# A change to a kernel

A Trainium2 kernel in Tile for eight cores. Each change is traced through the code before it is run; then its result is given, and at the end why.

## The inputs

From the reference program:

~~~python
kernel_name = 'mk_xattn_ffn_d1_seqx_r8_c1fb85'
~~~

The reference program's inputs, by name, type and shape, before any split over the cores:

~~~text
x: bfloat16 [32, 64, 128]
ctx_768: bfloat16 [32, 64, 96]
L0_xattn_Wq: bfloat16 [128, 128]
L0_xattn_Wk: bfloat16 [128, 96]
L0_xattn_Wv: bfloat16 [128, 96]
L0_xattn_Wo: bfloat16 [128, 128]
L0_ffn_Wr: bfloat16 [128, 8]
L0_ffn_W1: bfloat16 [8, 128, 512]
L0_ffn_b1: bfloat16 [8, 512]
L0_ffn_W2: bfloat16 [8, 512, 128]
L0_ffn_b2: bfloat16 [8, 128]
~~~

## The kernel

This version passes the check below.

~~~python
import numpy as np
import ml_dtypes
import concourse.bass as bass
from concourse import mybir
BF = mybir.dt.bfloat16
F16 = mybir.dt.float16
F32 = mybir.dt.float32
I32 = mybir.dt.int32
ALU = mybir.AluOpType
ACTF = mybir.ActivationFunctionType
AX = mybir.AxisListType
ET = mybir.EngineType
ROWS = ("core_a", "core_b", "hbm")
E, F, D, H, DK, CAP = 8, 512, 128, 16, 8, 64
SLOTS = E * CAP
STEP = 128
SCALE = float(DK) ** -0.5
SAFE = 1e25
def input_shard_spec():
    return {"x": (ROWS, None, None), "ctx_768": (ROWS, None, None)}
def _consts():
    upper = np.triu(np.ones((128, 128)), 1)
    base = np.tile(np.arange(8) * STEP, (128, 1))
    expand = np.zeros((128, SLOTS))
    for e in range(E):
        expand[e::32, e * CAP : (e + 1) * CAP] = 1
    root = (128 * 1e-5) ** 0.5
    eps = np.full((128, 1), float(ml_dtypes.bfloat16(root / 128)))
    eps[0] += root - eps.sum()
    return np.concatenate([upper, base, expand, eps], 1).astype(ml_dtypes.bfloat16)
def _scalars():
    p = np.arange(128)
    mask = np.stack([(p % 32 // 8 == j) for j in range(4)], 1)
    key = np.stack([STEP * (2 * ch + p // 64) + p % 64 for ch in range(4)], 1)
    e = np.arange(8)
    weight = np.tile(np.concatenate([STEP * e, STEP * (7 - e)]), (128, 1))
    misc = np.stack([p < 64, p >= 64, 64 + p % 64, STEP * p], 1)
    return np.concatenate([mask, key, weight, misc], 1).astype(np.float32)
def kernel(tc, ins, outs):
    nc = tc.nc
    x, ctx, out = ins["x"], ins["ctx_768"], outs[0]
    Wq, Wk, Wv, Wo = (ins["L0_xattn_W" + n] for n in "qkvo")
    Wr, W1, b1, W2, b2 = (ins["L0_ffn_" + n] for n in ("Wr", "W1", "b1", "W2", "b2"))
    V, A, T, G = nc.vector, nc.scalar, nc.tensor, nc.gpsimd
    cst_d = nc.inline_tensor(_consts(), name="cst")
    cf_d = nc.inline_tensor(_scalars(), name="cf")
    with (
        tc.sbuf_pool(name="sb", bufs=1) as sb,
        tc.psum_pool(name="ps", bufs=1) as ps,
        tc.manual_schedule(engines={ET.PE, ET.Activation, ET.DVE, ET.Pool}),
    ):
        def S(shape, dt=BF, name=None):
            return sb.tile(shape, dt, name=name, tag=name)
        banks = [ps.tile([128, 512], F32, name=f"bank{i}", tag=f"bank{i}") for i in range(8)]
        def P(bank, off, shape, name=None):
            n = int(np.prod(shape[1:]))
            v = banks[bank][0 : shape[0], off // 4 : off // 4 + n]
            dims = "abcd"[: len(shape) - 1]
            if len(shape) > 2:
                v = v.rearrange(f"p ({' '.join(dims)}) -> p {' '.join(dims)}", **dict(zip(dims, shape[1:])))
            return v
        def transpose(dst, src, rows=None):
            T.matmul(dst, lhsT=src, rhs=eye[:], start=True, stop=True)
        nc.scalar.preload_act_table_set("natural_log_exp_and_others")
        ct = S([128, 2, 96], BF, "ct")
        eye = S([128, 128], BF, "eye")
        G.memset(eye[:], 0.0)
        G.affine_select(out=eye[:], in_=eye[:], compare_op=ALU.not_equal, fill=1.0, base=0, pattern=[[-1, 128]],
                        channel_multiplier=1)
        xt = S([128, 2, 128], BF, "xt")
        nc.sync.dma_start(out=xt[:], in_=x[:, :, :].flatten_outer_dims().rearrange("(p t) d -> p t d", p=128))
        nc.sync.dma_start(out=ct[:], in_=ctx[:, :, :].flatten_outer_dims().rearrange("(p t) d -> p t d", p=128))
        wq, wk, wv, wo = S([128, 128], BF, "wq"), S([128, 96], BF, "wk"), S([128, 96], BF, "wv"), S([128, 128], BF, "wo")
        wr = S([128, 8], BF, "wr")
        for t, w in ((wk, Wk), (wq, Wq), (wv, Wv), (wo, Wo), (wr, Wr)):
            nc.sync.dma_start(out=t[:], in_=w[:, :])
        w1 = S([128, E, F], BF, "w1")
        nc.sync.dma_start(out=w1[:], in_=W1[:, :, :].rearrange("e d f -> d e f"))
        b1t = S([128, F], BF, "b1t")
        for c in range(4):
            nc.sync.dma_start(out=b1t[32 * c : 32 * c + 8, :], in_=b1[:, :])
        b2t = S([40, D], BF, "b2t")
        for c in range(2):
            nc.sync.dma_start(out=b2t[32 * c : 32 * c + 8, :], in_=b2[:, :])
        w2 = S([128, E, 4, D], BF, "w2")
        nc.sync.dma_start(out=w2[:], in_=W2[:, :, :].rearrange("e (p c) d -> p e c d", c=4))
        cf = S([128, 28], F32, "cf")
        G.dma_start(out=cf[:], in_=cf_d[:, :])
        cst = S([128, 128 + 8 + SLOTS + 1], BF, "cst")
        G.dma_start(out=cst[:], in_=cst_d[:, :])
        epsc = cst[:, 136 + SLOTS : 137 + SLOTS]
        upper, base, expand = cst[:, 0:128], cst[:, 128:136], cst[:, 136 : 136 + SLOTS]
        mask, slotid, weight, misc = cf[:, 0:4], cf[:, 4:8], cf[:, 8:24], cf[:, 24:28]
        iota = S([128, E, CAP], F16, "iota")
        G.iota(iota[:], pattern=[[STEP, E], [1, CAP]], base=0, channel_multiplier=0, allow_small_or_imprecise_dtypes=True)
        ones = S([128, 128], BF, "ones")
        V.memset(ones[:], 1.0)
        eps = S([128, 1], F32, "eps")
        V.memset(eps[:], 1e-5)
        vaug = S([128, 2, H, 2, 9], BF, "vaug")
        V.memset(vaug[:], 0.0)
        for b2_ in range(2):
            V.memset(vaug[64 * b2_ : 64 * b2_ + 64, :, :, b2_, 8:9], 1.0)
        ic = S([128, 2, 128], BF, "ic")
        V.tensor_scalar(out=ic[:, 1], in0=eye[:], scalar1=-1.0 / 128, scalar2=None, op0=ALU.add)
        V.tensor_copy(out=ic[:, 0], in_=eye[:])
        cen = ic[:, 1]
        every = S([128, 8, 2, 128], BF, "every")
        mine = S([128, 2, 128], BF, "mine")
        def warm(n, bank, cols=64, off=0):
            for _ in range(n):
                T.matmul(banks[bank][:, off : off + cols], lhsT=ones[:], rhs=ones[:, 0:cols], start=True, stop=True)
        def warm64(n, bank, cols=128, off=256):
            for _ in range(n):
                for k in range(2):
                    T.matmul(banks[bank][64 * k : 64 * k + 64, off : off + cols], lhsT=ones[:, 0:64], rhs=ones[:, 0:cols],
                             start=True, stop=True, tile_position=(0, 64 * k))
        xTp, cTp = P(0, 0, [128, 2, 128]), P(1, 0, [96, 2, 128])
        wkTp, wqTp, wvTp = P(2, 0, [96, 128]), P(3, 0, [128, 128]), P(7, 1024, [96, 128])
        xcp, kp, qp, rbc, vp = P(0, 0, [128, 2, 128]), P(4, 0, [128, 256]), P(5, 0, [128, 256]), P(6, 0, [128, 256]), P(7, 0, [128, 2, 128])
        sp = [P(g, 0, [128, 2, 4, 64]) for g in range(4)]
        xT = S([128, 2, 128], BF, "xT")
        xc = S([128, 4, 2, 32], BF, "xc")
        cT = S([96, 4, 2, 32], BF, "cT")
        wqT, wkT, wvT = S([128, 128], BF, "wqT"), S([96, 128], BF, "wkT"), S([96, 128], BF, "wvT")
        kT = S([128, 256], BF, "kT")
        km = S([128, 4, 256], BF, "km")
        rb = S([128, 256], BF, "rb")
        qT = S([128, 256], BF, "qT")
        st = S([128, 2, 6], F32, "st")
        mv = S([128, 2, 2], F32, "mv")
        rstd = S([128, 2], F32, "rstd")
        rstd16 = S([128, 2], BF, "rstd16")
        PT = S([128, 4, 2, 4, 64], BF, "PT")
        warm(33, 7)
        for t in range(2):
            V.bn_stats(out=st[:, t, :], in_=xt[:, t, :])
            transpose(xTp[:, t, :], xt[:, t, :])
        for t in range(2):
            V.bn_aggr(out=mv[:, t, :], in_=st[:, t, :])
        A.copy(out=xT[:], in_=xTp[:])
        warm(4, 7)
        for t in range(2):
            transpose(cTp[:, t, :], ct[:, t, :])
        A.activation(out=rstd[:], in_=mv[:, :, 1], func=ACTF.Ln, bias=eps[:])
        A.activation(out=rstd16[:], in_=rstd[:], func=ACTF.Exp, scale=-0.5)
        A.copy(out=cT[:], in_=cTp[:].rearrange("d t (b q) -> d b t q", b=4))
        warm(1, 7)
        transpose(wkTp[:], wk[:])
        T.matmul(xcp[:].rearrange("d t k -> d (t k)"), lhsT=cen, rhs=xT[:].rearrange("d t k -> d (t k)"), start=True, stop=True)
        V.tensor_copy(out=wkT[:], in_=wkTp[:])
        transpose(wqTp[:], wq[:])
        A.copy(out=xc[:], in_=xcp[:].rearrange("d t (b q) -> d b t q", b=4))
        V.tensor_copy(out=wqT[:], in_=wqTp[:])
        for t in range(2):
            T.matmul(rbc[:].rearrange("d (b t q) -> d t b q", b=4, t=2)[:, t], lhsT=rstd16[:, t : t + 1].to_broadcast([128, 128]),
                     rhs=eye[:].rearrange("k (b q) -> k b q", b=4), start=True, stop=True)
        V.tensor_copy(out=rb[:], in_=rbc[:])
        T.matmul(kp[:], lhsT=wkT[:], rhs=cT[:].rearrange("d b t q -> d (b t q)"), start=True, stop=True)
        warm(1, 7)
        T.matmul(qp[:], lhsT=wqT[:], rhs=xc[:].rearrange("d b t q -> d (b t q)"), start=True, stop=True)
        transpose(wvTp[:], wv[:])
        A.copy(out=kT[:], in_=kp[:])
        V.tensor_tensor(out=qT[:], in0=qp[:], in1=rb[:], op=ALU.mult)
        A.activation(out=km[:, 2, :], in_=kp[:], func=ACTF.Copy, scale=mask[:, 2:3])
        G.tensor_tensor(out=km[:, 3, :], in0=kT[:], in1=mask[:, 3:4].to_broadcast([128, 256]), op=ALU.mult)
        for j in range(2):
            V.tensor_scalar(out=km[:, j, :], in0=kT[:], scalar1=mask[:, j : j + 1], scalar2=None, op0=ALU.mult)
        A.copy(out=wvT[:], in_=wvTp[:])
        warm(11, 0)
        eye16 = S([128, 128], F16, "eye16")
        G.tensor_copy(out=eye16[:], in_=eye[:])
        for j in (2, 0, 3, 1):
            for bp in range(2):
                for b2_ in range(2):
                    cs = slice(128 * bp + 64 * b2_, 128 * bp + 64 * b2_ + 64)
                    for g in range(4):
                        r = slice(32 * g, 32 * g + 32)
                        T.matmul(sp[g][64 * b2_ : 64 * b2_ + 64, bp, j], lhsT=km[r, j, cs], rhs=qT[r, cs],
                                 start=True, stop=True, tile_position=(32 * g, 64 * b2_))
        for p in range(2):
            T.matmul(vp[:, p, :], lhsT=cT[:, 2 * p : 2 * p + 2].rearrange("d b t q -> d (b t q)"), rhs=wvT[:],
                     start=True, stop=True)
        for g in range(4):
            A.activation(out=PT[:, g], in_=sp[g], func=ACTF.Exp, scale=SCALE)
        for b2_ in range(2):
            r = slice(64 * b2_, 64 * b2_ + 64)
            V.tensor_copy(out=vaug[r, :, :, b2_, 0:8], in_=vp[r].rearrange("k b (h d) -> k b h d", h=H))
        warm64(4, 5)
        woP, rp, wop = P(6, 0, [128, 256]), P(6, 1024, [128, 8]), P(7, 0, [128, 8])
        T.matmul(woP[:], lhsT=wo[:], rhs=ic[:].rearrange("k a o -> k (a o)"), start=True, stop=True)
        T.matmul(rp, lhsT=cen, rhs=wr[:], start=True, stop=True)
        wrh = S([128, 2, 8], BF, "wrh")
        V.tensor_copy(out=wrh[:, 0, :], in_=rp)
        V.tensor_tensor(out=wrh[:, 1, :], in0=rp, in1=wrh[:, 0, :], op=ALU.subtract)
        wox = S([128, 256], BF, "wox")
        V.tensor_copy(out=wox[:], in_=woP[:])
        wowr = S([128, 8], BF, "wowr")
        po = [P(b, 0, [128, n, 2, 9]) for b, n in ((4, 8), (5, 4), (6, 4))]
        oTp = [P(2 + i, 0, [128, 128]) for i in range(2)]
        o = S([128, 2, H, 8], BF, "o")
        rden = S([128, H, 2], F32, "rden")
        cum, lg = P(7, 0, [128, 2, 8]), P(0, 0, [128, 2, 8])
        x1c = [P(1, 0, [128, 129]), P(4, 0, [128, 129])]
        def acc(out, lhsT, rhs, start, stop=False, pos=None):
            kw = {} if pos is None else {"tile_position": pos}
            T.matmul(out, lhsT=lhsT, rhs=rhs, start=start, stop=stop, skip_group_check=True, **kw)
        def o_transpose(hh):
            for b2_ in range(2):
                T.matmul(oTp[b2_][64 * hh : 64 * hh + 64], lhsT=o[:, b2_, 8 * hh : 8 * hh + 8].rearrange("q h d -> q (h d)"),
                         rhs=eye[:], start=True, stop=True, tile_position=(0, 64 * hh))
        def pv(g):
            p = po[max(0, g - 1)]
            for j in range(4):
                h = 4 * g + j
                for bp in range(2):
                    T.matmul(p[64 * bp : 64 * bp + 64, h % (8 if g < 2 else 4)].rearrange("q b d -> q (b d)"), lhsT=PT[:, g, bp, j, :],
                             rhs=vaug[:, bp, h].rearrange("k b d -> k (b d)"), start=True, stop=True,
                             tile_position=(0, 64 * bp))
        def normalise(h0, h1):
            hs, p = slice(h0, h1), po[max(0, h0 // 4 - 1)]
            V.reciprocal(out=rden[:, hs], in_=p[:, :, :, 8])
            V.tensor_tensor(out=o[:, :, hs].rearrange("q b h d -> q h b d"), in0=p[:, :, :, 0:8],
                            in1=rden[:, hs].unsqueeze(3).to_broadcast([128, h1 - h0, 2, 8]), op=ALU.mult)
        pv(0)
        pv(1)
        normalise(0, 8)
        warm64(7, 5)
        pv(2)
        normalise(8, 12)
        T.matmul(wop, lhsT=wo[:], rhs=wrh[:, 0, :], start=True, stop=False)
        T.matmul(wop, lhsT=wo[:], rhs=wrh[:, 1, :], start=False, stop=True)
        pv(3)
        normalise(12, 16)
        V.tensor_copy(out=wowr[:], in_=wop)
        o_transpose(0)
        warm64(10, 2)
        o_transpose(1)
        for t in range(2):
            acc(lg[:, t, :], xT[:, t, :], wrh[:, 0, :], t == 0)
            acc(lg[:, t, :], xT[:, t, :], wrh[:, 1, :], False)
        for t in range(2):
            acc(x1c[t][:, 0:128], xT[:, t, :], ic[:, 1], True)
            acc(x1c[t][:, 128:129], ones[:], epsc, False)
            acc(cum[:, t, :], eye[:], base, t == 0)
        bad = S([128, 32], BF, "bad")
        rok = S([128, 2, 32], F32, "rok")
        rd = rden[:].rearrange("p h b -> p (h b)")
        G.tensor_scalar(out=rok[:, 0], in0=rd, scalar1=1.0 / SAFE, scalar2=-512.0, op0=ALU.is_ge, op1=ALU.mult)
        G.tensor_scalar(out=rok[:, 1], in0=rd, scalar1=SAFE, scalar2=None, op0=ALU.is_le)
        G.tensor_tensor(out=rok[:, 0], in0=rok[:, 0], in1=rok[:, 1], op=ALU.mult)
        G.tensor_scalar(out=bad[:, 0:32], in0=rok[:, 0], scalar1=512.0, scalar2=None, op0=ALU.add)
        oT = S([128, 2, 2, 2, 32], BF, "oT")
        def o_evac():
            for b2_, cp in ((0, A.copy), (1, V.tensor_copy)):
                cp(out=oT[:, :, :, b2_, :].rearrange("i t b q -> i b t q"),
                   in_=oTp[b2_].rearrange("i (b t q) -> i b t q", b=2, t=2))
        o_evac()
        def oTt(t):
            return oT[:, t].rearrange("i b c q -> i (b c q)")
        for t in range(2):
            acc(lg[:, t, :], oTt(t), wowr[:], False, True)
        for t in range(2):
            acc(x1c[t][:, 0:128], oTt(t), wox[:, 128:256], False, True)
        yp = P(6, 0, [128, 2, 128])
        for t in range(2):
            acc(yp[:, t], xT[:, t, :], ic[:, 0], t == 0)
            acc(yp[:, t], oTt(t), wox[:, 0:128], False)
        warm(8, 5, 128, 256)
        mx = S([128, 2], F32, "mx")
        V.tensor_reduce(out=mx[:], in_=lg[:], axis=AX.X, op=ALU.max)
        oh = S([128, 2, 8], BF, "oh")
        V.tensor_tensor(out=oh[:], in0=lg[:], in1=mx[:].unsqueeze(2).to_broadcast([128, 2, 8]), op=ALU.is_equal)
        cnt = P(6, 1024, [128, 8])
        for t in range(2):
            acc(cnt, ones[:], oh[:, t, :], False, t == 1)
        acc(P(6, 1056, [128, 32]), ones[:], bad[:], False, True)
        acc(cum[:, 0, :], upper, oh[:, 0, :], False, True)
        acc(cum[:, 1, :], ones[:], oh[:, 0, :], False)
        acc(cum[:, 1, :], upper, oh[:, 1, :], False, True)
        dlt = S([128, 2, 8], F32, "dlt")
        V.tensor_tensor(out=dlt[:], in0=lg[:], in1=mx[:].unsqueeze(2).to_broadcast([128, 2, 8]), op=ALU.subtract)
        ssq = S([128, 2], F32, "ssq")
        sqs = S([128, 2, 129], BF, "sqs")
        xl = S([128, 2, 128], BF, "xl")
        key = S([128, 2], F32, "key")
        scr = S([128, 2, 8], F32, "scr")
        rstd2 = S([128, 2], F32, "rstd2")
        for t in range(2):
            A.activation(out=sqs[:, t], in_=x1c[t], func=ACTF.Square, scale=128.0 ** -0.5, accum_out=ssq[:, t : t + 1])
        A.activation(out=rstd2[:], in_=ssq[:], func=ACTF.Ln)
        A.activation(out=rstd2[:], in_=rstd2[:], func=ACTF.Exp, scale=-0.5)
        for t in range(2):
            V.tensor_copy(out=xl[:, t], in_=x1c[t][:, 0:128])
        nc.scalar.preload_act_table_set("gelu_and_others")
        ovw = S([128, 2, 8], F32, "ovw")
        ovi = S([128, 2], I32, "ovi")
        vb = S([128, 2], F32, "vb")
        same = S([128, 1], F32, "same")
        def rank(t):
            V.scalar_tensor_tensor(out=scr[:, t], in0=cum[:, t], scalar=1.0, in1=oh[:, t], op0=ALU.mult, op1=ALU.mult,
                                   accum_out=key[:, t : t + 1])
        V.scalar_tensor_tensor(out=ovw[:], in0=cnt.unsqueeze(1).to_broadcast([128, 2, 8]), scalar=float(CAP),
                               in1=weight.rearrange("p (k e) -> p k e", k=2), op0=ALU.is_gt, op1=ALU.mult)
        rank(0)
        rank(1)
        V.tensor_reduce(out=ovi[:], in_=ovw[:], axis=AX.X, op=ALU.max)
        w1o, w2o = S([128, 2, F], BF, "w1o"), S([128, 2, 4, D], BF, "w2o")
        _, eid = nc.values_load_multi_w_load_instructions(ovi[0:1, 0:2], engines=[ET.SP], min_val=0, max_val=7 * STEP,
                                                          skip_runtime_bounds_check_because="a maximum of weights 0..7*STEP")
        row = [eid[0], 7 * STEP - eid[1]]
        for k in range(2):
            nc.sync.dma_start(out=w1o[:, k, :], in_=W1[:, :, :].rearrange("e d f -> (e d) f")[bass.ds(row[k], 128), :])
        for k in range(2):
            nc.sync.dma_start(out=w2o[:, k].rearrange("p c d -> p (c d)"),
                              in_=W2[:, :, :].rearrange("e (p c) d -> (e p) (c d)", c=4)[bass.ds(row[k], 128), :])
        pm = S([128, 2, SLOTS], BF, "pm")
        cut = [slice(0, 320), slice(320, 512)]
        gp = [P(4, 0, [128, 320]), P(5, 0, [128, 192])]
        xs = S([128, SLOTS], BF, "xs")
        h = S([128, 4, SLOTS], BF, "h")
        b1v = b1t[:].rearrange("e (p c) -> e c p", c=4)
        w1v = w1[:].rearrange("d e (p c) -> d e c p", c=4)
        hp = [P(c, 0, [128, SLOTS]) for c in range(4)]
        for c in range(4):
            T.matmul(hp[c], lhsT=b1v[32 * c : 32 * c + 8, c, :], rhs=expand[32 * c : 32 * c + 8, :], start=True, stop=False,
                     tile_position=(32 * c, 0))
        warm(4, 5, 128, 256)
        keyp = P(7, 1024, [128, 2, 128])
        key16 = S([128, 2], F16, "key16")
        G.tensor_copy(out=key16[:], in_=key[:])
        G.tensor_tensor(out=dlt[:], in0=dlt[:], in1=rstd2[:].unsqueeze(2).to_broadcast([128, 2, 8]), op=ALU.mult)
        for t in range(2):
            acc(keyp[:, t], key16[:, t : t + 1].to_broadcast([128, 128]), eye16[:], False, True)
        ind = S([8, 2], BF, "ind")
        expo = S([8, 128], BF, "expo")
        dio = S([128, 2, CAP], F16, "dio")
        pmo = S([128, 2, 2, CAP], BF, "pmo")
        keyo = S([128, 1], F32, "keyo")
        keyt = S([128, 2], F32, "keyt")
        th = S([128, 2, 8], F32, "th")
        t1 = S([128, 2, 8], F32, "t1")
        sm = S([128, 2], F32, "sm")
        keyb = S([128, 2, 128], F16, "keyb")
        for t in range(2):
            V.tensor_scalar(out=pm[:, t, :], in0=iota[:].rearrange("p e s -> p (e s)"), scalar1=key[:, t : t + 1],
                            scalar2=rstd2[:, t : t + 1], op0=ALU.is_equal, op1=ALU.mult)
            for i in range(2):
                T.matmul(gp[i], lhsT=xl[:, t, :], rhs=pm[:, t, cut[i]], start=(t == 0), stop=(t == 1))
        vd = S([128, 2], F32, "vd")
        hpo = P(7, 0, [128, 4, 128])
        V.tensor_copy(out=keyb[:], in_=keyp)
        G.tensor_copy(out=vb[:, 0:1], in_=ovi[:, 0:1])
        G.tensor_scalar(out=vb[:, 1:2], in0=ovi[:, 1:2], scalar1=-1.0, scalar2=float(7 * STEP), op0=ALU.mult, op1=ALU.add)
        G.tensor_scalar(out=ind[:], in0=vb[0:8], scalar1=misc[0:8, 3:4], scalar2=None, op0=ALU.is_equal)
        A.activation(out=th[:], in_=dlt[:], func=ACTF.Tanh, scale=0.5)
        G.tensor_copy(out=expo[:].rearrange("p (k s) -> p k s", k=2), in_=ind[:].unsqueeze(2).to_broadcast([8, 2, CAP]))
        G.tensor_scalar(out=t1[:], in0=th[:], scalar1=-1.0, scalar2=1.0, op0=ALU.mult, op1=ALU.add)
        V.scalar_tensor_tensor(out=dio[:], in0=iota[:, 0:1, :].to_broadcast([128, 2, CAP]), scalar=float(CAP),
                               in1=vb[:].unsqueeze(2).to_broadcast([128, 2, CAP]), op0=ALU.add, op1=ALU.add)
        A.copy(out=xs[:, cut[0]], in_=gp[0])
        V.tensor_copy(out=xs[:, cut[1]], in_=gp[1])
        G.tensor_scalar(out=same[:], in0=vb[:, 0:1], scalar1=vb[:, 1:2], scalar2=4096.0, op0=ALU.is_equal, op1=ALU.mult)
        G.tensor_copy(out=vd[:, 0:1], in_=vb[:, 0:1])
        G.tensor_tensor(out=vd[:, 1:2], in0=same[:], in1=vb[:, 1:2], op=ALU.add)
        G.tensor_tensor(out=keyt[:], in0=misc[:, 0:2], in1=vd[:], op=ALU.mult)
        V.reciprocal(out=t1[:], in_=t1[:])
        for t in range(2):
            V.tensor_scalar(out=pmo[:, t], in0=dio[:], scalar1=key[:, t : t + 1], scalar2=rstd2[:, t : t + 1],
                            op0=ALU.is_equal, op1=ALU.mult)
            if t == 0:
                V.tensor_reduce(out=sm[:], in_=t1[:], axis=AX.X, op=ALU.add)
        def up(c, e0=0, e1=E):
            for e in range(e0, e1):
                T.matmul(hp[c][:, e * CAP : (e + 1) * CAP], lhsT=w1v[:, e, c, :], rhs=xs[:, e * CAP : (e + 1) * CAP],
                         start=False, stop=(e == E - 1))
            if e1 == E:
                A.activation(out=h[:, c, :], in_=hp[c], func=ACTF.Gelu)
        gpo = P(6, 1536, [128, 128])
        xso = S([128, 128], BF, "xso")
        up(0)
        for c in range(4):
            acc(hpo[:, c, :], b1v[0:8, c, :], expo[0:8], c == 0)
        up(1)
        up(2, 0, 4)
        for t in range(2):
            acc(gpo, xl[:, t, :], pmo[:, t].rearrange("p k s -> p (k s)"), False, t == 1)
        up(2, 4)
        up(3)
        c4, s4 = S([1, 40], F32, "c4"), S([1, 2], F32, "s4")
        flag = S([1, 1], I32, "flag")
        row = P(6, 1024, [1, 40])
        V.tensor_scalar(out=sm[:], in0=sm[:], scalar1=2.0, scalar2=-8.0, op0=ALU.mult, op1=ALU.add)
        pmx = S([128, 2], BF, "pmx")
        with nc.allow_low_precision("bf16 matmul operand"):
            V.reciprocal(out=pmx[:], in_=sm[:])
        V.tensor_copy(out=xso[:], in_=gpo)
        V.tensor_reduce(out=s4[:, 1:2], in_=cnt[0:1], axis=AX.X, op=ALU.add)
        V.tensor_scalar(out=c4[:], in0=row, scalar1=2.0 * CAP, scalar2=4.0, op0=ALU.is_gt, op1=ALU.mult)
        G.tensor_tensor(out=keyo[:], in0=keyt[:, 0:1], in1=keyt[:, 1:2], op=ALU.add)
        G.tensor_tensor(out=keyo[:], in0=keyo[:], in1=misc[:, 2:3], op=ALU.add)
        pb = P(0, 0, [128, 2, 128])
        pmT = S([128, 5, 2, 128], BF, "pmT")
        for t in range(2):
            T.matmul(pb[:, t], lhsT=pmx[:, t : t + 1].to_broadcast([128, 128]), rhs=eye[:], start=True, stop=True)
        for ch in range(5):
            V.scalar_tensor_tensor(out=pmT[:, ch], in0=keyb[:], scalar=keyo[:] if ch == 4 else slotid[:, ch : ch + 1], in1=pb,
                                   op0=ALU.is_equal, op1=ALU.mult)
            if ch == 0:
                V.tensor_scalar(out=s4[:, 1:2], in0=s4[:, 1:2], scalar1=256.0, scalar2=None, op0=ALU.is_gt)
                V.scalar_tensor_tensor(out=c4[:], in0=row, scalar=float(CAP), in1=c4[:], op0=ALU.is_gt, op1=ALU.add,
                                       accum_out=s4[:, 0:1])
            if ch == 1:
                V.scalar_tensor_tensor(out=flag[:], in0=s4[:, 0:1], scalar=3.0, in1=s4[:, 1:2], op0=ALU.is_ge, op1=ALU.max)
        op = [P(4 + i, 0, [128, 2, 128]) for i in range(2)]
        os_ = S([128, 5, 128], BF, "os_")
        for ch in (0, 2, 1, 3):
            i = 32 * (ch // 2)
            r = slice(i, i + 8)
            acc(op[ch // 2][:, ch % 2, :], expand[r, 128 * ch : 128 * ch + 128], b2t[r], ch % 2 == 0, pos=(i, 0))
        def down(c, i):
            for ch in (2 * i, 2 * i + 1):
                for k in range(2):
                    e = 2 * ch + k
                    acc(op[ch // 2][64 * k : 64 * k + 64, ch % 2, :], h[:, c, e * CAP : (e + 1) * CAP], w2[:, e, c, :],
                        False, c == 3, (0, 64 * k))
        def unsort(ch):
            for t in range(2):
                acc(yp[:, t], pmT[:, ch, t, :], os_[:, ch, :], False, ch == 4)
        opo = P(1, 0, [128, 128])
        ho = S([128, 4, 128], BF, "ho")
        for c in range(4):
            for k in range(2):
                acc(hpo[:, c, CAP * k : CAP * k + CAP], w1o[:, k, :].rearrange("d (p c) -> d c p", c=4)[:, c, :],
                    xso[:, CAP * k : CAP * k + CAP], False, True)
        A.activation(out=ho[:], in_=hpo, func=ACTF.Gelu)
        acc(opo, expo[0:8], b2t[0:8], True)
        for c in range(4):
            for i in range(2):
                down(c, i)
        A.copy(out=os_[:, 0:2], in_=op[0])
        for c in range(4):
            for k in range(2):
                acc(opo[64 * k : 64 * k + 64, :], ho[:, c, CAP * k : CAP * k + CAP], w2o[:, k, c, :], False, c == 3, (0, 64 * k))
        A.copy(out=os_[:, 2:4], in_=op[1])
        V.tensor_copy(out=os_[:, 4], in_=opo)
        for ch in range(5):
            unsort(ch)
        slow = nc.values_load(flag[0:1, 0:1], engines=[ET.PE, ET.Activation, ET.DVE], min_val=0, max_val=1,
                              skip_runtime_bounds_check_because="a comparison")
        A.copy(out=mine[:], in_=yp)
        with tc.If(slow, preferred_fallthrough_block=False):
            Pq = S([128, 4, 2, 4, 64], BF, "Pq")
            sS = S([128, 2, 4, 64], F32, "sS")
            smx = S([128, 2, 4], F32, "smx")
            for g in range(4):
                r = slice(32 * g, 32 * g + 32)
                for j in range(4):
                    for bp in range(2):
                        for b2_ in range(2):
                            cs = slice(128 * bp + 64 * b2_, 128 * bp + 64 * b2_ + 64)
                            T.matmul(sp[g][64 * b2_ : 64 * b2_ + 64, bp, j], lhsT=qT[r, cs], rhs=km[r, j, cs],
                                     start=True, stop=True, tile_position=(32 * g, 64 * b2_))
                V.tensor_reduce(out=smx[:], in_=sp[g], axis=AX.X, op=ALU.max)
                V.tensor_tensor(out=sS[:], in0=sp[g], in1=smx[:].unsqueeze(3).to_broadcast([128, 2, 4, 64]), op=ALU.subtract)
                A.activation(out=Pq[:, g], in_=sS[:], func=ACTF.Exp, scale=SCALE)
                for j in range(4):
                    for bp in range(2):
                        for b2_ in range(2):
                            r = slice(64 * b2_, 64 * b2_ + 64)
                            T.matmul(sp[g][r, bp, j], lhsT=Pq[r, g, bp, j], rhs=eye[r, r], start=True, stop=True,
                                     tile_position=(64 * b2_, 64 * b2_))
                V.tensor_copy(out=PT[:, g], in_=sp[g])
            for g in range(4):
                pv(g)
            normalise(0, 8)
            normalise(8, 12)
            normalise(12, 16)
            for hh in range(2):
                o_transpose(hh)
            o_evac()
            for t in range(2):
                acc(lg[:, t, :], xT[:, t, :], wrh[:, 0, :], t == 0)
                acc(lg[:, t, :], xT[:, t, :], wrh[:, 1, :], False)
                acc(lg[:, t, :], oTt(t), wowr[:], False, True)
                acc(x1c[t][:, 0:128], xT[:, t, :], ic[:, 1], True)
                acc(x1c[t][:, 0:128], oTt(t), wox[:, 128:256], False, True)
            V.tensor_reduce(out=mx[:], in_=lg[:], axis=AX.X, op=ALU.max)
            first = S([128, 2, 8], F32, "first")
            fmx = S([128, 2], F32, "fmx")
            mx8 = mx[:].unsqueeze(2).to_broadcast([128, 2, 8])
            V.tensor_tensor(out=first[:], in0=lg[:], in1=mx8, op=ALU.is_equal)
            V.tensor_tensor(out=dlt[:], in0=lg[:], in1=mx8, op=ALU.subtract)
            V.scalar_tensor_tensor(out=first[:], in0=weight[:, 8:16].unsqueeze(1).to_broadcast([128, 2, 8]), scalar=1.0,
                                   in1=first[:], op0=ALU.add, op1=ALU.mult)
            V.tensor_reduce(out=fmx[:], in_=first[:], axis=AX.X, op=ALU.max)
            V.tensor_tensor(out=first[:], in0=first[:], in1=fmx[:].unsqueeze(2).to_broadcast([128, 2, 8]), op=ALU.is_equal)
            for t in range(2):
                A.activation(out=sqs[:, t, 0:128], in_=x1c[t][:, 0:128], func=ACTF.Square, accum_out=ssq[:, t : t + 1])
            A.activation(out=rstd2[:], in_=ssq[:], func=ACTF.Ln, scale=1.0 / 128, bias=eps[:])
            A.activation(out=rstd2[:], in_=rstd2[:], func=ACTF.Exp, scale=-0.5)
            for t in range(2):
                V.tensor_scalar(out=xl[:, t], in0=x1c[t][:, 0:128], scalar1=rstd2[:, t : t + 1], scalar2=None, op0=ALU.mult)
                A.activation(out=th[:, t], in_=dlt[:, t], func=ACTF.Exp, scale=rstd2[:, t : t + 1],
                             accum_out=sm[:, t : t + 1])
            V.reciprocal(out=sm[:], in_=sm[:])
            V.tensor_tensor(out=first[:], in0=first[:], in1=sm[:].unsqueeze(2).to_broadcast([128, 2, 8]), op=ALU.mult)
            xnp, x1p = P(5, 0, [128, 2, 128]), P(7, 0, [128, 2, 128])
            xnT = S([128, 2, 128], BF, "xnT")
            res = S([128, 2, 128], F32, "res")
            hs_ = S([128, 4, 256], BF, "hs_")
            for t in range(2):
                transpose(xnp[:, t, :], xl[:, t, :])
                acc(x1p[:, t, :], xT[:, t, :], ic[:, 0], t == 0)
                acc(x1p[:, t, :], oTt(t), wox[:, 0:128], False, True)
            V.tensor_copy(out=xnT[:], in_=xnp)
            V.tensor_copy(out=res[:], in_=x1p)
            for e in range(E):
                sel = expand[0:8, e * CAP : e * CAP + 1]
                for c in range(4):
                    T.matmul(hp[c][:, 0:256], lhsT=b1v[0:8, c, :], rhs=sel.to_broadcast([8, 256]), start=True, stop=False)
                    T.matmul(hp[c][:, 0:256], lhsT=w1v[:, e, c, :], rhs=xnT[:].rearrange("d t k -> d (t k)"), start=False,
                             stop=True)
                    A.activation(out=hs_[:, c], in_=hp[c][:, 0:256], func=ACTF.Gelu)
                for t in range(2):
                    T.matmul(op[t][:, 0], lhsT=sel.to_broadcast([8, 128]), rhs=b2t[0:8], start=True, stop=False)
                    for c in range(4):
                        T.matmul(op[t][:, 0], lhsT=hs_[:, c, 128 * t : 128 * t + 128], rhs=w2[:, e, c, :], start=False,
                                 stop=(c == 3))
                    V.scalar_tensor_tensor(out=res[:, t], in0=op[t][:, 0], scalar=first[:, t, e : e + 1], in1=res[:, t],
                                           op0=ALU.mult, op1=ALU.add)
            A.copy(out=mine[:], in_=res[:])
        ovw_ = out[:, :, :].flatten_outer_dims().rearrange("(r p t) d -> p r t d", r=8, p=128)
        pieces = [slice(0, 24), slice(24, 64), slice(64, 104), slice(104, 128)]
        with tc.collective(replica_groups=[list(range(8))], shared_outs=[every[:]], sems=4) as cc:
            for i, r in enumerate(pieces):
                cc.remote_dma_broadcast_einops(every[r], mine[r], remote_sem=cc.sems[i], repeat="R p t f -> S p R t f")
            for i, r in enumerate(pieces):
                cc.wait_inc(cc.sems[i], 16, acquire=[every[r]])
                nc.sync.dma_start(out=ovw_[r], in_=every[r])
~~~

## The check

Each version is built for the chip and then run in the instruction-level simulator with its race detector on. The run must end, and the outputs must be finite and agree with the reference within bounds. A version can fail by a data race, a semaphore race, a deadlock, NaN or inf, wrong values, a read of memory that it has not written, or a refusal by the build. The simulator fills memory that was never written with NaN and refuses most reads of bytes that still belong to an earlier tile. Tile gives a tile its slot at its first write; tiles of one tag take their slots in the order in which the code first writes them, while other ready work may be reordered; a deadlock over slots is found when the kernel is built.

## Change 1, to the kernel above

~~~diff
--- before.py
+++ after.py
@@ -328,8 +328,8 @@
         warm(4, 5, 128, 256)
         keyp = P(7, 1024, [128, 2, 128])
         key16 = S([128, 2], F16, "key16")
+        G.tensor_tensor(out=dlt[:], in0=dlt[:], in1=rstd2[:].unsqueeze(2).to_broadcast([128, 2, 8]), op=ALU.mult)
         G.tensor_copy(out=key16[:], in_=key[:])
-        G.tensor_tensor(out=dlt[:], in0=dlt[:], in1=rstd2[:].unsqueeze(2).to_broadcast([128, 2, 8]), op=ALU.mult)
         for t in range(2):
             acc(keyp[:, t], key16[:, t : t + 1].to_broadcast([128, 128]), eye16[:], False, True)
         ind = S([8, 2], BF, "ind")
@@ -352,8 +352,10 @@
         V.tensor_copy(out=keyb[:], in_=keyp)
         G.tensor_copy(out=vb[:, 0:1], in_=ovi[:, 0:1])
         G.tensor_scalar(out=vb[:, 1:2], in0=ovi[:, 1:2], scalar1=-1.0, scalar2=float(7 * STEP), op0=ALU.mult, op1=ALU.add)
+        for c in range(4):
+            acc(hpo[:, c, :], b1v[0:8, c, :], expo[0:8], c == 0)
+        A.activation(out=th[:], in_=dlt[:], func=ACTF.Tanh, scale=0.5)
         G.tensor_scalar(out=ind[:], in0=vb[0:8], scalar1=misc[0:8, 3:4], scalar2=None, op0=ALU.is_equal)
-        A.activation(out=th[:], in_=dlt[:], func=ACTF.Tanh, scale=0.5)
         G.tensor_copy(out=expo[:].rearrange("p (k s) -> p k s", k=2), in_=ind[:].unsqueeze(2).to_broadcast([8, 2, CAP]))
         G.tensor_scalar(out=t1[:], in0=th[:], scalar1=-1.0, scalar2=1.0, op0=ALU.mult, op1=ALU.add)
         V.scalar_tensor_tensor(out=dio[:], in0=iota[:, 0:1, :].to_broadcast([128, 2, CAP]), scalar=float(CAP),
@@ -370,22 +372,18 @@
                             op0=ALU.is_equal, op1=ALU.mult)
             if t == 0:
                 V.tensor_reduce(out=sm[:], in_=t1[:], axis=AX.X, op=ALU.add)
-        def up(c, e0=0, e1=E):
-            for e in range(e0, e1):
+        def up(c):
+            for e in range(E):
                 T.matmul(hp[c][:, e * CAP : (e + 1) * CAP], lhsT=w1v[:, e, c, :], rhs=xs[:, e * CAP : (e + 1) * CAP],
                          start=False, stop=(e == E - 1))
-            if e1 == E:
-                A.activation(out=h[:, c, :], in_=hp[c], func=ACTF.Gelu)
+            A.activation(out=h[:, c, :], in_=hp[c], func=ACTF.Gelu)
         gpo = P(6, 1536, [128, 128])
         xso = S([128, 128], BF, "xso")
         up(0)
-        for c in range(4):
-            acc(hpo[:, c, :], b1v[0:8, c, :], expo[0:8], c == 0)
         up(1)
-        up(2, 0, 4)
+        up(2)
         for t in range(2):
             acc(gpo, xl[:, t, :], pmo[:, t].rearrange("p k s -> p (k s)"), False, t == 1)
-        up(2, 4)
         up(3)
         c4, s4 = S([1, 40], F32, "c4"), S([1, 2], F32, "s4")
         flag = S([1, 1], I32, "flag")
~~~

### Trace

1. The diff, in order.
   - Hunk 1 swaps two Pool instructions: the `dlt` multiply by `rstd2` now precedes `G.tensor_copy(out=key16[:], in_=key[:])`. Buffers: dlt, rstd2, key, key16.
   - Hunk 2a inserts the four `acc(hpo[:, c, :], b1v[0:8, c, :], expo[0:8], c == 0)` matmuls after the Pool writes of `vb`. Buffers: PSUM bank 7 (all 2048 bytes), b1t, expo.
   - Hunk 2b moves the Tanh on `dlt` one line up, past the write of `ind`.
   - Hunk 3 drops the partial ranges of `up`, removes the old `hpo` bias loop after `up(0)`, and turns `up(2, 0, 4)` and `up(2, 4)` into one `up(2)` before the `gpo` matmuls. Banks 0-3, 6 and 7.

2. Hunk 1: can the earlier multiply read something unready? `rstd2` is written by the Ln and the Exp on ScalarE, and `dlt` by `V.tensor_tensor(out=dlt[:], in0=lg[:], ...)`, all far above. `key16` is still written before `acc(keyp[:, t], key16[:, t : t + 1]...)`. All operands are SBUF, legal for Pool. Neither instruction reads the other's output, so Pool merely takes `rstd2` first. This closes on those lines.

3. Hunk 2b: Tanh reads `dlt`, whose last write is now the first Pool line of hunk 1, and writes `th`, read afterwards by `G.tensor_scalar(out=t1[:], in0=th[:], ...)`. `ind` is untouched by it. The swap is between two engines with no shared bytes. Closed.

4. Hunk 2a, bank 7. Does the bias write destroy `keyp`, at bytes 1024-2047 of bank 7? `hpo` is `P(7, 0, [128, 4, 128])`: c=0 covers bytes 0-511, c=1 512-1023, c=2 1024-1535, c=3 1536-2047. The last reader of `keyp` is `V.tensor_copy(out=keyb[:], in_=keyp)`, two Pool lines earlier in the code, so Tile records a write-after-read. The `cum` readers, `rank(0)` and `rank(1)`, are earlier still. `start` is true only at c=0; the Trainium skill's PSUM page says that clears the bits of the whole bank, so c=1 to 3 overwrite, and later `w1o` matmuls accumulate. Bank 7 closes.

5. Hunk 2a, operands. `b1v[0:8, c, :]` is [8, 128] from `b1t`, loaded by DMA at the top. `expo[0:8]` is [8, 128]. Shapes agree with a [128, 128] output. Who writes `expo` before these four reads? The declaration `expo = S([8, 128], BF, "expo")` writes nothing. The only write in the kernel is `G.tensor_copy(out=expo[:].rearrange("p (k s) -> p k s", k=2), in_=ind[:]...)`, which now stands three instructions below the loop: after the Tanh and after the write of `ind`.

6. Could the dependency tracker still make PE wait for that copy? Tile's dependencies follow the traced access history. At c=0 the history of `expo` holds no write, so there is no read-after-write edge to record. At c=1, 2 and 3 it is the same. When the Pool copy is traced, it sees four earlier reads and becomes a write after them. The edge therefore runs from the matmuls to the copy, the wrong way for the data. PE is under `manual_schedule`, so its stream keeps the four matmuls ahead of `up(0)`.

7. Does another loop write or reload the bias later? Hunk 3 deletes the old loop, which followed `G.tensor_copy(out=expo...)` and read complete data. No second bias matmul for `hpo` remains. In the old place, the first trip had all 8 x 128 values of `expo` ready; now the first trip has none of them.

8. Is the stale content harmless? `expo` has its own tag with `bufs=1`, and no earlier tile carries that tag, so no previous contents of its own exist. Memory never written holds NaN in the simulator, and with the slot given only at a first write, the read even precedes the placement. Had the run gone on, NaN would enter `hpo`, then `ho`, `opo`, `os_[:, 4]` and `yp`; but the read itself comes first. Could it instead be a slot deadlock? The copy waits on the matmuls, and the matmuls wait on no event from the copy in the printed lines, so no cycle is shown.

9. Hunk 3: the full `up(c)` issues e=0 to 7 with `stop` at e=7 and then the Gelu, the same work as the two halves of `up(2)`. `gpo` at bank 6 bytes 1536-2047 reads `xl` and `pmo`, both written above; it now runs after all of `up(2)`. `hp[2]` is bank 2 and `gpo` is bank 6, so there is no crossing. No call with range arguments remains in the printed code. Closed.

10. Weighing: hunks 1, 2b and 3 only reorder independent work. The moved bias loop reads `expo` before its sole write, on every schedule. The forecast is a refused read of unwritten memory at the first `hpo` bias matmul; NaN downstream is the second reading, and a build objection to an unplaced tile the third.

Verdict before the run: it reads memory that it has not written, or goes out of bounds (chance of passing: 3 in 100).

### Result

The version read memory that it had not written, or went out of bounds.

~~~text
concourse.bass_interp.WorkerFailure: Worker process crashed during simulation: 1 (exit code 1), 2 (exit code 1), 3 (exit code 1), 4 (exit code 1), 5 (exit code 1), 6 (exit code 1), 7 (exit code 1), 8 (exit code 1)
Worker 1 raised RuntimeError: Attempt to read data for sbuf tensor expo_524 (id: 71) accessed memory that's uninitialized
(The other workers' errors are in this exception's `raised`, and on stderr.)
~~~

## Trying a fix

Step 5 found this fault: the message's `expo_524` is `expo`, read by the moved `hpo` bias matmuls before its sole write, the Pool copy from `ind`. All 8 workers crashed; the printed error is worker 1's. The loop must follow that copy.

~~~diff
--- before.py
+++ after.py
@@ -353,9 +353,9 @@
         G.tensor_copy(out=vb[:, 0:1], in_=ovi[:, 0:1])
         G.tensor_scalar(out=vb[:, 1:2], in0=ovi[:, 1:2], scalar1=-1.0, scalar2=float(7 * STEP), op0=ALU.mult, op1=ALU.add)
-        for c in range(4):
-            acc(hpo[:, c, :], b1v[0:8, c, :], expo[0:8], c == 0)
         A.activation(out=th[:], in_=dlt[:], func=ACTF.Tanh, scale=0.5)
         G.tensor_scalar(out=ind[:], in0=vb[0:8], scalar1=misc[0:8, 3:4], scalar2=None, op0=ALU.is_equal)
         G.tensor_copy(out=expo[:].rearrange("p (k s) -> p k s", k=2), in_=ind[:].unsqueeze(2).to_broadcast([8, 2, CAP]))
+        for c in range(4):
+            acc(hpo[:, c, :], b1v[0:8, c, :], expo[0:8], c == 0)
         G.tensor_scalar(out=t1[:], in0=th[:], scalar1=-1.0, scalar2=1.0, op0=ALU.mult, op1=ALU.add)
         V.scalar_tensor_tensor(out=dio[:], in0=iota[:, 0:1, :].to_broadcast([128, 2, CAP]), scalar=float(CAP),
~~~

The four matmuls now follow the write of all 8 x 128 values of `expo`, so each read gets a real dependency, while they still precede `up(0)` as the change intended. The new PE wait reaches Pool and `ovi`, neither of which needs a later PE instruction, so no cycle appears. `keyb` has already read `keyp` in bank 7. The other reorderings keep their writers first; a hidden fault there is the small remaining risk. Chance of passing: 95 in 100.

The patched version passed the check.

The run confirms the cure: the four bias matmuls now follow the write of `expo` and still precede `up(0)`; the patched version was not run on a chip. Only their place above the Tanh, the `ind` write and the copy into `expo` is given up. In PE's stream `up(0)` now stands behind a wait on the Pool copy; the old place, between `up(0)` and `up(1)`, would also do. The other hunks passed together, none tested alone.

## Why change 1 failed

Tile builds dependencies from accesses in traced order, so a read must follow in code the write it needs; the rule comes from the language's dependency tracking, and the runs agree with it. Before the change the loop stood after `up(0)`, below the Pool copy, which protected it.

A chip would be harmed (not run): PE would read whatever bytes lie there in place of the expert selector, so the bias added to the overflow experts' hidden values would be wrong unless those bytes happened to match it.

The trace in hindsight. The forecast was right. Step 5 decided it, by finding that the sole write of `expo` stands below the loop; step 6 added that the dependency runs the wrong way. Both hold.

The result settles step 8's doubt: the read of unwritten bytes was reported, rather than a slot deadlock or NaN reaching an output, and step 10's build objection did not occur. The closures of steps 2, 3, 4 and 9 agree with the pass of the patched version, which keeps the swapped Pool lines, the earlier Tanh and the whole `up(2)`, and places the loop after the read of `keyp` and ahead of `up(0)`.

To carry over. When a change moves an instruction earlier in a Tile kernel, find for each operand that it reads the write that supplies its data, and check that this write still stands above the read in the code; a write that follows supplies no wait for the read.
